# A change to a kernel

A Trainium2 kernel in raw Bass. Each change is traced through the code before it is run; then its result is given, and at the end why.

## The inputs

From the reference program:

~~~python
kernel_name = 'mk_adaln_ffn_d1_seqx_r8_534d3f'
~~~

The reference program's inputs, by name, type and shape:

~~~text
x: float32 [128, 32, 512]
cond_512: float32 [128, 64]
L0_cond_weights: float32 [4, 32, 32, 3]
L0_cond_biases: float32 [4, 32]
L0_cond_mod_w: float32 [4, 32, 64]
L0_cond_mod_b: float32 [4, 32]
L0_ffn_gate_w: float32 [16, 512]
L0_ffn_bias: float32 [16]
L0_ffn_Wg: float32 [16, 256, 512]
L0_ffn_Wu: float32 [16, 256, 512]
L0_ffn_Wd: float32 [16, 512, 256]
L0_ffn_Sg: float32 [256, 512]
L0_ffn_Su: float32 [256, 512]
L0_ffn_Sd: float32 [512, 256]
~~~

## The kernel

This version passes the check below. Parts that the changes do not touch are left out, as marked.

~~~python
from contextlib import ExitStack
import concourse.bass as bass
from concourse import mybir
P = 128
F32 = mybir.dt.float32
F32R = mybir.dt.float32r
BF16 = mybir.dt.bfloat16
I32 = mybir.dt.int32
U32 = mybir.dt.uint32
ALU = mybir.AluOpType
ACT = mybir.ActivationFunctionType
AX_X = mybir.AxisListType.X
def mk_adaln_ffn(nc, x, styleT, cw, cb, modT, mod_b, gateT, ebias, Wup, Wdn, Sup, Sdn, out):
    B, C, L = x.shape
    NL, _, _, K = cw.shape
    SD = styleT.shape[0]
    E, _, HC, I2 = Wup.shape
    I, H = I2 // 2, HC * P
    TOPK = 4
    T = B * C
    G = T // P
    NB = P // C
# ... lines 23 to 26 left out
    COLS = T // P
    PAD = 2 * P
    TAPS = (3, 6, 3, 6)
    TAP0 = (0, 3, 9, 12)
    NT = sum(TAPS)
    UP, SAME, DOWN, SQ = K, K + 1, K + 3, K + 6
    NM = K + 6
    Q = P // C
    W = 2 * L // Q
    SCALE = 1.0 / float(C * K * K) ** 0.5
    assert L == 512 and H == L and C * NB == P and 2 * I == 512 and NL == 4 and K == 3
# ... lines 38 to 43 stand in the diff
    with ExitStack() as ctx:
        def sb(name, shape, dt=F32):
            return ctx.enter_context(nc.sbuf_tensor(name, shape, dt))
        def sem(name):
            return ctx.enter_context(nc.semaphore(name))
        bank = [ctx.enter_context(nc.psum_tensor(f"bank{i}", [P, 512], F32)) for i in range(8)]
        ident = sb("ident", [P, P])
        tri = sb("tri", [P, P], BF16)
        ones = sb("ones", [P, P], BF16)
        iota_e = sb("iota_e", [P, E])
# ... lines 54 to 61 stand in the diff
        wsq = sb("wsq", [P, NL, C, K])
        big = sb("big", [P, NM + 4, Q, C])
        cwt = [sb("cwt_hi", [P, NM, P], F32R), sb("cwt_lo", [P, NM, P], F32R)]
        wsqt = sb("wsqt", [P, NL, P])
        modwt = sb("modwt", [SD, NL, NB, C])
        styt = sb("styt", [SD, B])
        modb = sb("modb", [P, NL])
        cbias = sb("cbias", [P, NL])
        s = sb("s", [P, NL, B])
        s2 = sb("s2", [P, NL, B])
        dv = sb("dv", [P, NL, B])
# ... lines 73 to 79 stand in the diff
        gnat = sb("gnat", [P, HC, E])
        gwt = sb("gwt", [P, HC, 2, E], F32R)
        all_lists = sb("all_lists", [P, E * COLS, 2])
        zrow = sb("zrow", [P, H])
# ... lines 84 to 95 left out
        t2 = sb("t2", [P, NB, W])
        t3 = sb("t3", [P, NB, W])
        t3f = sb("t3f", [P, NB])
        hrow = sb("hrow", [P, 2, NB, L // Q])
        orow = sb("orow", [P, 2, L])
        xt = [sb("xt_hi", [P, 2, HC, P], F32R), sb("xt_lo", [P, 2, HC, P], F32R)]
# ... lines 102 to 128 stand in the diff
        before = sb("before", [P, E + 1, E])
        iota_b = sb("iota_b", [P, E + 1], I32)
# ... lines 131 to 148 left out
        names = ("style_loaded taps_loaded bias_loaded gate_loaded iota_done consts_done dve_step taps_ready mats_ready wsqt_ready "
                 "s_psum diag_t wts_hi wts_lo dem_psum sqrt_done s_ready scales_ready "
                 "raw_loaded w_hi w_lo fill_written "
                 "x_loaded0 x_loaded1 base_loaded0 base_loaded1 x0_hi x0_lo "
# ... lines 153 to 159 stand in the diff
        S = {n: sem(n) for n in names}
        LANDS = {nc.gpsimd.engine: "pool", nc.scalar.engine: "act", nc.vector.engine: "dve", nc.tensor.engine: "pe"}
        def land(eng):
            eng.sem_inc(S[f"landed_{LANDS[eng.engine]}"], 1)
# ... lines 164 to 169 left out
        def lo_passes(pe, dst, terms, last=True):
# ... lines 171 to 177 left out
        def routed(eng, first_job, other_jobs):
# ... lines 179 to 181 left out
            with eng.Fori(0, turns) as p:
                first = eng.value_load(table[0:1, bass.ds(p * 2, 1), 2], min_val=0, max_val=JOBS)
                for u in range(2):
                    i = p * 2 + u
                    def one():
                        at = first_job(i, first, 1 - u)
# ... lines 188 to 198 left out
        def matrices(eng, blocks, copy):
            for q in blocks:
                rows = slice(C * q, C * q + C)
# ... lines 202 to 205 left out
                for at, many, l, back in ((SAME, 2, 2, q + 1), (DOWN, 3, 3, 2 * q)):
                    for m in range(many):
                        lo, hi = max(0, back - Q * m), min(Q, back - Q * m + TAPS[l])
                        if lo < hi:
                            tap = TAP0[l] + Q * m - back
                            r = copy(big[rows, at + m, lo:hi, :], mats[rows, tap + lo:tap + hi])
# ... lines 212 to 217 stand in the diff
            sp.dma_start(modwt[:], modT).then_inc(S["style_loaded"], 16)
            sp.dma_start(styt[:], styleT).then_inc(S["style_loaded"], 16)
            for q in range(Q):
                sp.dma_start(wnat[C * q:C * q + C].rearrange("o l i k -> o l (i k)"),
# ... lines 222 to 225 left out
            sp.dma_start(wdraw[:], Sdn).then_inc(S["raw_loaded"], 16)
            sp.dma_start(xraw[:, 1, :], x_rows[P:2 * P, :]).then_inc(S["x_loaded1"], 16)
# ... lines 228 to 235 stand in the diff
                if not (isinstance(g, int) and g == 0):
                    sp.wait_ge(S["l1_done"], g * 2)
                for q, (plane, src, dst) in enumerate(((1, 0, 1), (0, 0, 0), (1, 0, 0), (0, 1, 0))):
                    n = W - src - dst
                    for b in range(NB):
                        sp.dma_start(x1[C * q:C * q + C, :, b, dst:dst + n].bitcast(F32),
                                     x1p[C * b:C * b + C, :, plane, src:src + n].bitcast(F32)).then_inc(S["x1_stacked"], 16)
# ... lines 243 to 246 left out
            def body(g, par, k, head=False, tail=0):
                if tail < 2:
                    if tail < 1 or g < G - 1:
                        stack(g + 1)
                    if tail < 1 and not (isinstance(g, int) and g == G - 3):
                        sp.wait_ge(S["x0_hi"], g + 2)
                        sp.wait_ge(S["x0_lo"], g + 2)
                        sp.dma_start(xraw[:, 1 - par, :], x_rows[bass.ds(P * (g + 3), P), :]).then_inc(S[f"x_loaded{1 - par}"], 16)
                if not head:
                    sp.wait_ge(S["o_ready"], g)
                    sp.dma_start(out[bass.ds(P * (g - 1), P), :], orow[:, 1 - par, :]).then_inc(S[f"o_written{1 - par}"], 16)
                    if tail < 1:
                        sp.dma_start(xbase[:, 1 - par, :], x_rows[bass.ds(P * (g + 1), P), :]).then_inc(S[f"base_loaded{1 - par}"], 16)
                if tail < 2:
                    sp.wait_ge(S["h_ready"], g + 1)
                    for q in range(Q):
                        sp.dma_start(h_rows[bass.ds(P * g, P), q * (L // Q):(q + 1) * (L // Q)].rearrange("(b c) w -> c b w", b=NB),
                                     hrow[C * q:C * q + C, par]).then_inc(S[f"h_written{par}"], 16)
            def load_expert(number):
                sp.dma_start(wraw[:], Wup[bass.ds(number, 1)].rearrange("a p c i -> p (a c) i")).then_inc(S["raw_loaded"], 16)
                sp.dma_start(wdraw[:], Wdn[bass.ds(number, 1)].rearrange("a p c h -> p (a c) h")).then_inc(S["raw_loaded"], 16)
# ... lines 268 to 272 left out
            with sp.Fori(1, (G - 4) // 2) as it:
                for u in range(2):
                    body(it * 2 + (1 + u), (1 + u) % 2, None)
            body(G - 3, 1, None)
            body(G - 2, 0, None, tail=1)
# ... lines 278 to 285 stand in the diff
            with sp.Fori(0, experts) as i:
                sp.wait_ge(S["w_lo"], (i + 2) * (HC + IC))
                load_expert(sp.value_load(table[0:1, bass.ds(i + 1, 1), 0], min_val=0, max_val=E - 1))
            sp.wait_ge(S["raw_loaded"], (experts + 2) * 32)
            sp.sem_inc(S["landed_sp"], 1)
        @block.gpsimd
# ... lines 292 to 298 stand in the diff
            pool.memset(ones[:], 1.0).then_inc(S["iota_done"], 1)
            pool.wait_ge(S["iota_done"], 7)
            pool.affine_select(out=ident[:], in_=ident[:], compare_op=ALU.not_equal, fill=1.0, base=0,
# ... lines 302 to 321 stand in the diff
            pool.wait_ge(S["h_written1"], 16 * Q * (G // 2))
            def column(i):
                return pool.value_load(table[0:1, bass.ds(i, 1), 1], min_val=0, max_val=(E - 1) * COLS)
            def gather(u):
                pool.indirect_dma_start(out=xg[:, u, :], out_offset=None, in_=h_rows,
                                        in_offset=bass.IndirectOffsetOnAxis(ap=gid[:, u, :], axis=0)).then_inc(S[f"b_gathered{u}"], 16)
# ... lines 328 to 332 left out
            pool.wait_ge(S["o_written0"], 16 * (G // 2))
            pool.wait_ge(S["o_written1"], 16 * (G // 2))
            def add(u):
                pool.indirect_dma_start(out=out, out_offset=bass.IndirectOffsetOnAxis(ap=sid[:, u, :], axis=0),
                                        in_=yb[:, u, :], in_offset=None, compute_op=ALU.add).then_inc(S[f"b_added{u}"], 16)
# ... lines 338 to 349 left out
            def job(j, here, ahead):
                for u in range(2):
                    pool.wait_ge(S[f"b_gathered{u}"], 16 * (j + 1))
                    land(pool)
                    pool.tensor_copy(gid[:, u, :], all_ids[:, bass.ds(ahead + u, 1)]).then_inc(S["gather_id"], 1)
# ... lines 355 to 360 left out
                for u in range(2):
                    pool.tensor_copy(sid_next[:, u, :], all_ids[:, bass.ds(here + u, 1)]).then_inc(S["scatter_id"], 1)
# ... lines 363 to 365 left out
            with pool.Fori(0, experts) as i:
                here, ahead = column(i), column(i + 1)
                first = pool.value_load(table[0:1, bass.ds(i, 1), 2], min_val=0, max_val=JOBS)
                last = pool.value_load(table[0:1, bass.ds(i, 1), 4], min_val=0, max_val=JOBS - 1)
                with pool.If(first < last):
                    with pool.Fori(first, last) as j:
                        at = in_lists((j - first) * 2 + here, 0, E * COLS - 4)
# ... lines 373 to 381 left out
        def _(act):
# ... lines 383 to 388 left out
            for q in range(Q):
                act.dma_start(modb[C * q:C * q + C, :], mod_b.rearrange("l c -> c l"), allow_slow_non_contiguous=True).then_inc(S["bias_loaded"], 16)
                act.dma_start(cbias[C * q:C * q + C, :], cb.rearrange("l c -> c l"), allow_slow_non_contiguous=True).then_inc(S["bias_loaded"], 16)
            act.dma_start(biasrow[:], ebias.rearrange("(a e) -> a e", a=1).broadcast_to([P, E])).then_inc(S["bias_loaded"], 16)
            act.wait_ge(S["taps_ready"], 1)
            matrices(act, range(Q // 2, Q), lambda dst, src: act.activation(dst, src, ACT.Copy)).then_inc(S["mats_ready"], 1)
            for n, (src, at, m) in enumerate(MATRICES):
                act.wait_ge(S["diag_t"], n + 1) if src is not None else act.wait_ge(S["mats_ready"], 2)
                act.activation(cwt[0][:, at:at + m, :].rearrange("p t m -> p (t m)"), of_matrices(src, at, m),
                               ACT.Copy).then_inc(S["wts_hi"], 1)
            def first_in(g, par, k):
                act.wait_ge(S[f"x_loaded{par}"], 16 * (k + 1))
                land(act)
                act.activation(x0[0][:, 1:L + 1], xraw[:, par, :], ACT.Copy, scale=own[:, 0, bass.ds(g, 1)]).then_inc(S["x0_hi"], 1)
            def evac(g, samples, src, dst, l, done):
                for n, b in enumerate(samples):
                    r = act.activation(dst[:, n], src[:, n], ACT.Identity, scale=cA[:, l, bass.ds(g * NB + b, 1)],
                                       bias=cB[:, l, bass.ds(g * NB + b, 1)])
                r.then_inc(done, 1)
            def layer0(g):
                act.wait_ge(S["l0_done"], g + 1)
                if not (isinstance(g, int) and g == 0):
                    act.wait_ge(S["x1_ready"], g * 2)
# ... lines 412 to 418 stand in the diff
                    act.wait_ge(S["xt_t"], g)
                    act.activation(xt[0][:, 0].rearrange("p q (b c) -> p q b c", b=NB),
                                   bank[5][:].rearrange("p (b q c) -> p q b c", b=NB, q=Q), ACT.Copy).then_inc(S["xt_hi"], 1)
                if tail < 1:
                    layer0(g + 1)
                if tail < 2:
                    for ph in range(2):
                        act.wait_ge(S["l1_done"], g * 2 + (ph + 1))
                        if stage:
                            act.wait_ge(S["x2_ready"], g * 4 - 2 + 2 * ph)
# ... lines 429 to 434 left out
                if stage:
# ... lines 436 to 438 left out
                    act.activation(sg[:, 0, :], bank[6][:, 0:I], ACT.Sigmoid).then_inc(S["sg_ready"], 1)
                for ph in range(2):
# ... lines 441 to 443 left out
                    if tail < 2:
                        act.wait_ge(S["l2_done"], g * 2 + (ph + 1))
                        if stage:
                            act.wait_ge(S["x3_ready"], g * 4 - 2 + 2 * ph)
# ... lines 448 to 458 stand in the diff
                        act.wait_ge(S[f"h_written{par}"], k[0] * (16 * Q))
                        act.wait_ge(S["xt_t"], g - 1)
                    land(act)
                    evac(g, range(NB), bank[1][:].rearrange("p (b w) -> p b w", b=NB), hrow[:, par], 3, S["h_ready"])
# ... lines 463 to 470 left out
            layer0(0)
            first_in(1, 1, 0)
# ... lines 473 to 485 stand in the diff
                act.wait_ge(S["b_xt_t"], j * 2 + (u + 1))
                act.activation(xt[0][:, u].rearrange("p c t -> p (c t)"), bank[4 + u][:], ACT.Copy).then_inc(S["b_xt_hi"], 1)
            for u in range(2):
                turned_in(0, u)
            def job(j, ahead, b):
# ... lines 491 to 493 left out
                def gate(u):
                    act.wait_ge(S["b_up"], j * 2 + (u + 1))
                    act.activation(sg[:, u, :], bank[u][:, 0:I], ACT.Sigmoid).then_inc(S["b_sg"], 1)
# ... lines 497 to 517 left out
        def _(dve):
            count = [0]
            def link(ins):
                ins.then_inc(S["dve_step"], 1)
                count[0] += 1
                dve.wait_ge(S["dve_step"], count[0])
            flat = lambda a: a.rearrange("p l i k -> p (l i) k")
            dve.memset(zrow[:], 0.0)
            dve.memset(epsb[:], 1e-8)
            dve.memset(big[:].rearrange("p t b c -> p (t b c)"), 0.0)
            for a in range(2):
                dve.memset(x0[a][:, 0:L + 2:L + 1].bitcast(F32), 0.0)
# ... lines 530 to 536 stand in the diff
                            pad_i[:].rearrange("p (n a) -> p n a", n=1).broadcast_to([P, E * COLS // 2, 2]))
            link(dve.tensor_copy(iota_e[:], iota_ei[:]))
            dve.tensor_copy(tok[:], tok_i[:])
            dve.tensor_scalar(region[:], iota_e[:], float(T), None, ALU.mult)
            link(dve.tensor_scalar(thresh[:], iota_e[:], float(JOB), None, ALU.mult))
# ... lines 542 to 544 left out
            dve.memset(tsum[:], 0.0).then_inc(S["consts_done"], 1)
            def owns(n, a):
                for b in range(NB):
                    rows = slice(C * b, C * b + C)
                    r = dve.tensor_copy(own[rows, n, :], a[rows, 0, :].rearrange("p (g b) -> p g b", b=NB)[:, :, b])
                return r
            dve.wait_ge(S["taps_loaded"], 16 * Q)
# ... lines 552 to 571 left out
            ins = dve.reduce_sum(mats[:, NT:NT + 4, :].rearrange("p l i -> p (l i)"), flat(wsq[:]), AX_X)
            link(ins)
            dve.memset(tsum[:], 0.0).then_inc(S["taps_ready"], 1)
            matrices(dve, range(Q // 2), dve.tensor_copy).then_inc(S["mats_ready"], 1)
            dve.wait_ge(S["s_psum"], 1)
            dve.wait_ge(S["bias_loaded"], 16 * (2 * Q + 1))
# ... lines 578 to 583 left out
            for n, (src, at, m) in enumerate(MATRICES):
                dve.wait_ge(S["wts_hi"], n + 1)
                dve.tensor_tensor(cwt[1][:, at:at + m, :].rearrange("p t m -> p (t m)"), of_matrices(src, at, m),
                                  cwt[0][:, at:at + m, :].rearrange("p t m -> p (t m)").bitcast(F32), ALU.subtract).then_inc(S["wts_lo"], 1)
            def first_in(g, par, k):
                dve.wait_ge(S["x0_hi"], g + 1)
                dve.scalar_tensor_tensor(out=x0[1][:, 1:L + 1], in0=xraw[:, par, :], scalar=own[:, 0, bass.ds(g, 1)],
                                         in1=x0[0][:, 1:L + 1].bitcast(F32), op0=ALU.mult, op1=ALU.subtract).then_inc(S["x0_lo"], 1)
# ... lines 592 to 601 left out
            link(inverse(2))
            stt(out=cA[:, 1, :], in0=s[:, 1, :], scalar=SCALE, in1=s[:, 2, :], op0=ALU.mult, op1=ALU.mult)
            stt(out=cA[:, 2, :], in0=d[:, 2, :], scalar=SCALE, in1=s[:, 3, :], op0=ALU.mult, op1=ALU.mult)
            dve.tensor_scalar(cA[:, 3, :], d[:, 3, :], SCALE, None, ALU.mult)
# ... lines 606 to 612 stand in the diff
            def weights_lo(n, b, c):
                dst = wup[b][1][:, c, :] if c < HC else wdn[b][1][:, c - HC, :]
# ... lines 615 to 618 left out
            base = [count[0], 0, None]
            def step(ins):
                base[1] += 1
                ins.then_inc(S["dve_step"], 1)
                dve.wait_ge(S["dve_step"], base[0] + base[1] if base[2] is None else base[2] + base[1])
            def minus(lo, src, hi):
                return dve.tensor_tensor(lo, src, hi.bitcast(F32), ALU.subtract)
            def layer0(g):
                dve.wait_ge(S["t1_ready"], g + 1)
                if not (isinstance(g, int) and g == 0):
                    dve.wait_ge(S["x1_stacked"], g * (16 * Q * NB))
# ... lines 630 to 649 stand in the diff
                    dve.tensor_tensor(turned(xt[1]), bank[5][:].rearrange("p (b q c) -> p q b c", b=NB, q=Q),
# ... lines 651 to 664 stand in the diff
                if stage:
                    dve.wait_ge(S["sg_ready"], g)
                    step(dve.tensor_tensor(z[:, 0, :], sg[:, 0, :], bank[6][:, 0:I], ALU.mult))
                    dve.tensor_tensor(z[:, 0, :], z[:, 0, :], bank[6][:, I:2 * I], ALU.mult).then_inc(S["z_ready"], 1)
                for ph in range(2):
# ... lines 670 to 673 left out
                    if tail < 2:
                        two = slice(2 * ph, 2 * ph + 2)
# ... lines 676 to 681 left out
                        dve.wait_ge(S["t3_ready"], g * 2 + (ph + 1))
# ... lines 683 to 688 left out
                        dve.wait_ge(S["x3_ready"], g * 4 + (2 * ph + 1))
                        if ph == 1:
                            minus(x3[1][half, 1, :, 0], t3f[half], x3[0][half, 1, :, 0])
# ... lines 692 to 717 stand in the diff
                    dve.wait_ge(S["down_done"], g)
                    dve.wait_ge(S[f"base_loaded{1 - par}"], (k + 1) * 16)
                    if not (early and g < 3):
                        dve.wait_ge(S[f"o_written{1 - par}"], k * 16)
                    dve.tensor_tensor(orow[:, 1 - par, :], xbase[:, 1 - par, :], bank[5][:], ALU.add).then_inc(S["o_ready"], 1)
            assert P * E * COLS == P << 9 and COLS * P == T and P == 1 << 7
            layer0(0)
# ... lines 725 to 742 stand in the diff
            rows = lambda a: a.rearrange("p (a e) -> p a e", a=1).broadcast_to([P, E + 1, E])
            dve.tensor_copy(cnt[:, 1:E], bank[7][:, 1:E])
            link(dve.tensor_scalar(cnt[:, 0:1], bank[7][:, 0:1], 1.0, None, ALU.max))
            link(dve.tensor_tensor(over[:], wide(cnt[:]), thresh[:].rearrange("p (a m) -> p a m", a=1).broadcast_to([P, E, E]), ALU.is_gt))
# ... lines 747 to 780 left out
            dve.memset(tsum[:], 0.0).then_inc(S["b_zt_lo"], 2)
# ... lines 782 to 784 left out
            def job(j, ahead, b, at):
# ... lines 786 to 788 left out
                def glu(u):
                    dve.wait_ge(S["b_sg"], j * 2 + (u + 1))
                    dve.tensor_tensor(z[:, u, :], sg[:, u, :], bank[u][:, 0:I], ALU.mult).then_inc(S["dve_step"], 1)
                    dve.wait_ge(S["dve_step"], j * 2 + (count[0] + u + 1))
                    dve.tensor_tensor(z[:, u, :], z[:, u, :], bank[u][:, I:2 * I], ALU.mult).then_inc(S["b_z"], 1)
# ... lines 794 to 797 left out
                def weighted(u):
                    dve.wait_ge(S["b_down"], j * 2 + (u + 1))
                    dve.wait_ge(S[f"b_added{u}"], 16 * (j + 2))
                    dve.tensor_scalar(yb[:, u, :], bank[6 + u][:], all_lists[:, bass.ds(at + u, 1), 1], None,
                                      ALU.mult).then_inc(S["b_y"], 1)
# ... lines 803 to 815 left out
            def first_job(i, first, b):
                at = dve.value_load(table[0:1, bass.ds(i, 1), 1], min_val=0, max_val=(E - 1) * COLS)
# ... lines 818 to 824 left out
        def _(pe):
# ... lines 826 to 829 left out
            pe.wait_ge(S["iota_done"], 9)
# ... lines 831 to 839 left out
            def up(u, b):
# ... lines 841 to 847 left out
            def layer0(g):
# ... lines 849 to 854 left out
                hi_passes(pe, bank[0][:], same)
                pe.wait_ge(S["x0_lo"], g + 1)
# ... lines 857 to 874 stand in the diff
                        pe.wait_ge(S["o_ready"], g - 1)
                    for c in range(HC):
                        r = pe.transpose(bank[5][:, P * c:P * c + P], hrow[:, 1 - par, c, :], ident[:])
                    r.then_inc(S["xt_t"], 1)
                if tail < 2:
# ... lines 880 to 885 left out
                    for ph in range(2):
# ... lines 887 to 889 left out
                        pe.wait_ge(S["x1_stacked"], (g + 1) * (16 * Q * NB))
                        hi_passes(pe, dst, terms)
                        lo_passes(pe, dst, terms).then_inc(S["l1_done"], 1)
                if stage:
# ... lines 894 to 900 left out
                    lo_passes(pe, bank[6][:], up(0, 0)).then_inc(S["up_done"], 1)
                if tail < 2:
                    if stage:
                        pe.wait_ge(S["t3_ready"], g * 2)
                    for ph in range(2):
# ... lines 906 to 910 left out
                        pe.wait_ge(S["x2_ready"], g * 4 + (2 * ph + 1))
                        if ph == 1:
                            hi_passes(pe, bank[1][:, 0:NB], first)
                        hi_passes(pe, dst, terms)
                        pe.wait_ge(S["x2_ready"], g * 4 + (2 * ph + 2))
                        if ph == 1:
                            lo_passes(pe, bank[1][:, 0:NB], first)
# ... lines 918 to 925 stand in the diff
                        pe.wait_ge(S["t1_ready"], g + 2)
                    elif not (early and g == 1):
                        pe.wait_ge(S["logit_ready"], g - 1)
# ... lines 929 to 939 left out
                if tail < 2:
                    pe.wait_ge(S["t2_ready"], g * 2 + 1)
                    dst = bank[1][:].rearrange("p (b w) -> p b w", b=NB)
                    terms = [columns(DOWN, P, lambda a: x3[a][:, 1, :, 0:W // 2]),
                             columns(DOWN + 1, P, lambda a: x3[a][:, 0, :, 1:W // 2 + 1]),
                             columns(DOWN + 2, P, lambda a: x3[a][:, 1, :, 1:W // 2 + 1])]
                    pe.wait_ge(S["x3_ready"], g * 4 + 3)
                    hi_passes(pe, dst, terms)
# ... lines 948 to 965 stand in the diff
                    pe.wait_ge(S["o_ready"], G)
                else:
# ... lines 968 to 974 left out
            def job(j, ahead, b):
# ... lines 976 to 981 left out
                lo_passes(pe, bank[0][:], up(0, b)).then_inc(S["b_up"], 1)
# ... lines 983 to 987 left out
                lo_passes(pe, bank[1][:], up(1, b)).then_inc(S["b_up"], 1)
# ... lines 989 to 1009 left out
def _laid_out(inputs):
# ... lines 1011 to 1013 left out
    NB = P // x.shape[1]
    E, I, H = Wg.shape
    up = lambda g, u: np.concatenate([g, u], -2).swapaxes(-1, -2).reshape(*g.shape[:-2], P, H // P, 2 * I)
# ... lines 1017 to 1032 left out
def kernel(**inputs):
# ... lines 1034 to 1043 left out
    B, C, L = inputs["x"].shape
# ... lines 1045 to 1048 left out
~~~

## The check

Each version is built for the chip and then run in the instruction-level simulator with its race detector on. The run must end, and the outputs must be finite and agree with the reference within bounds. A version can fail by a data race, a semaphore race, a deadlock, NaN or inf, wrong values, a read of memory that it has not written, or a refusal by the build. The simulator fills memory that was never written with NaN and refuses most reads of bytes that still belong to an earlier tile.

## Change 1, to the kernel above

~~~diff
--- before.py
+++ after.py
@@ -38,6 +38,10 @@
     JOBS = TOPK * T // JOB + E
     BK = (1 / 8, 3 / 8, 3 / 8, 1 / 8)
     UPK = tuple(2 * b for b in BK)
+    R = 4
+    ROUNDS = G // R - 1
+    LAST = R * ROUNDS
+    assert G % R == 0 and R % 2 == 0
     x_rows = x.rearrange("b c l -> (b c) l")
     h_rows = nc.dram_tensor("h_rows", [T + PAD, H], F32, kind="Internal").ap()
     lists = nc.dram_tensor("lists", [P * E * COLS, 2], F32, kind="Internal").ap()
@@ -54,8 +58,8 @@
         iota_ei = sb("iota_ei", [P, E], I32)
         region = sb("region", [P, E])
         thresh = sb("thresh", [P, E])
-        tok = sb("tok", [P, 1])
-        tok_i = sb("tok_i", [P, 1], I32)
+        tok = sb("tok", [P, R])
+        tok_i = sb("tok_i", [P, R], I32)
         pad_i = sb("pad_i", [P, 2], I32)
         wnat = sb("wnat", [P, NL, C, K])
         mats = sb("mats", [P, NT + 4, C])
@@ -73,7 +77,7 @@
         d = sb("d", [P, NL, B])
         cA = sb("cA", [P, NL, B])
         cB = sb("cB", [P, NL, B])
-        edge = sb("edge", [P, B])
+        edge = sb("edge", [P, B, 2])
         own = sb("own", [P, 3, G])
         epsb = sb("epsb", [P, 1])
         biasrow = sb("biasrow", [P, E])
@@ -102,27 +106,26 @@
         sg = sb("sg", [P, 2, I])
         z = sb("z", [P, 2, I])
         zt = [sb("zt_hi", [P, 2, IC, P], F32R), sb("zt_lo", [P, 2, IC, P], F32R)]
-        logit = sb("logit", [P, E])
-        lpart = sb("lpart", [P, E])
-        sig = sb("sig", [P, E])
-        sc = sb("sc", [P, E])
-        top = sb("top", [P, 8])
-        topi = sb("topi", [P, 8], U32)
-        topf = sb("topf", [P, TOPK])
-        tsum = sb("tsum", [P, 1])
-        tsum2 = sb("tsum2", [P, 1])
-        trec = sb("trec", [P, 1])
-        hot = sb("hot", [P, TOPK, E])
-        mask = sb("mask", [P, E], BF16)
-        cum = sb("cum", [P, 2, E], BF16)
-        pos = sb("pos", [P, E])
-        hotpos = sb("hotpos", [P, TOPK, E])
-        key = sb("key", [P, TOPK])
-        key_i = sb("key_i", [P, TOPK], I32)
-        lane_i = sb("lane_i", [P, TOPK], I32)
-        col_i = sb("col_i", [P, TOPK], I32)
-        place = sb("place", [P, 2, TOPK], I32)
-        entry = sb("entry", [P, 2, TOPK, 2])
+        logit = sb("logit", [P, R, E])
+        sig = sb("sig", [P, R, E])
+        sc = sb("sc", [P, R, E])
+        top = sb("top", [P, R, 8])
+        topi = sb("topi", [P, R, 8], U32)
+        topf = sb("topf", [P, R, TOPK])
+        tsum = sb("tsum", [P, R])
+        tsum2 = sb("tsum2", [P, R])
+        trec = sb("trec", [P, R])
+        hot = sb("hot", [P, R, TOPK, E])
+        mask = sb("mask", [P, R + 1, E], BF16)
+        msum = sb("msum", [P, E], BF16)
+        pos = sb("pos", [P, R, E])
+        hotpos = sb("hotpos", [P, R, TOPK, E])
+        key = sb("key", [P, R, TOPK])
+        key_i = sb("key_i", [P, R, TOPK], I32)
+        lane_i = sb("lane_i", [P, R, TOPK], I32)
+        col_i = sb("col_i", [P, R, TOPK], I32)
+        place = sb("place", [P, 3, R, TOPK], I32)
+        entry = sb("entry", [P, 3, R, TOPK, 2])
         cnt = sb("cnt", [P, E])
         over = sb("over", [P, E, E])
         njobs = sb("njobs", [P, E])
@@ -153,7 +156,7 @@
                  "l0_done l1_done l2_done l3_done t1_ready t2_ready t3_ready h_ready "
                  "x1_ready x1_stacked x2_ready x3_ready xt_t xt_hi xt_lo up_done sg_ready z_ready "
                  "logits_done sig_ready mask_ready prefix_done place_ready zt_t zt_hi zt_lo down_done "
-                 "o_ready h_written0 h_written1 o_written0 o_written1 scattered0 scattered1 "
+                 "o_ready h_written0 h_written1 o_written0 o_written1 scattered scattered0 scattered1 "
                  "lists_loaded count_done table_ready ids_ready logit_ready "
                  "gather_id b_gathered0 b_gathered1 b_xt_t b_xt_hi b_xt_lo b_up b_sg b_z b_zt_t b_zt_hi b_zt_lo "
                  "b_down b_y scatter_id b_added0 b_added1 landed_pool landed_act landed_dve landed_pe landed_sp").split()
@@ -212,6 +215,10 @@
             return r
         def of_matrices(src, at, m):
             return big[:, at:at + m].rearrange("p t q c -> p (t q c)") if src is None else bank[src][:, 0:m * P]
+        def scored(g, u):
+            if isinstance(g, int):
+                return 1 if g > LAST else R if g >= R and g % R == 0 else 0
+            return R if u == 0 else 0
         block = ctx.enter_context(nc.Block())
         @block.sync
         def _(sp):
@@ -228,8 +235,7 @@
             for g in range(2):
                 sp.dma_start(xbase[:, g, :], x_rows[P * g:P * g + P, :]).then_inc(S[f"base_loaded{g}"], 16)
             sp.wait_ge(S["consts_done"], 1)
-            for n in range(PAD // P):
-                sp.dma_start(h_rows[T + P * n:T + P * n + P, :], zrow[:]).then_inc(S["fill_written"], 16)
+            sp.dma_start(h_rows[T:T + P, :], zrow[:]).then_inc(S["fill_written"], 16)
             sp.dma_start(lists.rearrange("(p n) w -> p n w", p=P), all_lists[:]).then_inc(S["fill_written"], 16)
             def stack(g):
                 sp.wait_ge(S["x1_ready"], g * 2 + 2)
@@ -278,8 +284,9 @@
             sp.dma_start(xbase[:, 1, :], x_rows[P * (G - 1):P * G, :]).then_inc(S["base_loaded1"], 16)
             body(G - 1, 1, None, tail=1)
             body(G, 0, None, tail=2)
-            sp.wait_ge(S["scattered0"], 16 * TOPK * (G // 2))
-            sp.wait_ge(S["scattered1"], 16 * TOPK * (G // 2))
+            sp.wait_ge(S["scattered"], 16 * TOPK * R * ROUNDS + 16)
+            for par in range(2):
+                sp.wait_ge(S[f"scattered{par}"], 16 * TOPK * (R // 2))
             sp.dma_start(all_lists[:], lists.rearrange("(p n) w -> p n w", p=P)).then_inc(S["lists_loaded"], 16)
             sp.wait_ge(S["table_ready"], 1)
             experts = sp.value_load(meta[0:1, 1:2], min_val=1, max_val=E)
@@ -292,7 +299,7 @@
         def _(pool):
             pool.iota(iota_ei[:], pattern=[[1, E]], base=0, channel_multiplier=0).then_inc(S["iota_done"], 1)
             pool.iota(iota_b[:], pattern=[[1, E + 1]], base=0, channel_multiplier=0).then_inc(S["iota_done"], 1)
-            pool.iota(tok_i[:], pattern=[[0, 1]], base=0, channel_multiplier=1).then_inc(S["iota_done"], 1)
+            pool.iota(tok_i[:], pattern=[[P, R]], base=0, channel_multiplier=1).then_inc(S["iota_done"], 1)
             pool.iota(pad_i[:], pattern=[[P, 2]], base=T, channel_multiplier=1).then_inc(S["iota_done"], 1)
             pool.memset(ident[:], 0.0).then_inc(S["iota_done"], 1)
             pool.memset(tri[:], 1.0).then_inc(S["iota_done"], 1)
@@ -302,20 +309,23 @@
                                pattern=[[-1, P]], channel_multiplier=1).then_inc(S["iota_done"], 1)
             pool.affine_select(out=tri[:], in_=tri[:], compare_op=ALU.is_gt, fill=0.0, base=0,
                                pattern=[[1, P]], channel_multiplier=-1).then_inc(S["iota_done"], 1)
-            pool.wait_ge(S["fill_written"], 16 * (PAD // P + 1))
+            pool.wait_ge(S["fill_written"], 16 * 2)
+            pool.dma_start(h_rows[T + P:T + 2 * P, :], zrow[:]).then_inc(S["scattered"], 16)
             assert PAD // P == 2
             for n in range(PAD // P):
                 pool.dma_start(out[T + P * n:T + P * n + P, :], zrow[:]).then_inc(S[f"b_added{n}"], 16)
-            def scatter(g, par):
-                pool.wait_ge(S["place_ready"], g + 1)
+            def scatter(number, home, groups, done):
+                pool.wait_ge(S["place_ready"], number)
                 land(pool)
-                for k in range(TOPK):
-                    pool.indirect_dma_start(
-                        out=lists, out_offset=bass.IndirectOffsetOnAxis(ap=place[:, par, k:k + 1], axis=0),
-                        in_=entry[:, par, k, :], in_offset=None).then_inc(S[f"scattered{par}"], 16)
-            with pool.Fori(0, G // 2) as it:
-                for u in range(2):
-                    scatter(it * 2 + u, u)
+                for r in range(groups):
+                    for k in range(TOPK):
+                        pool.indirect_dma_start(
+                            out=lists, out_offset=bass.IndirectOffsetOnAxis(ap=place[:, home, r, k:k + 1], axis=0),
+                            in_=entry[:, home, r, k, :], in_offset=None).then_inc(S[done], 16)
+            with pool.Fori(0, ROUNDS) as it:
+                scatter(it + 1, 2, R, "scattered")
+            for r in range(R):
+                scatter(ROUNDS + r + 1, r % 2, 1, f"scattered{r % 2}")
             pool.wait_ge(S["table_ready"], 1)
             pool.wait_ge(S["ids_ready"], 1)
             pool.wait_ge(S["h_written0"], 16 * Q * (G // 2))
@@ -412,7 +422,7 @@
                 land(act)
                 act.activation(t1[:], bank[0][:].rearrange("p (w two) -> p two w", two=2), ACT.Identity,
                                scale=own[:, 1, bass.ds(g, 1)], bias=own[:, 2, bass.ds(g, 1)]).then_inc(S["t1_ready"], 1)
-            def body(g, par, k, tail=0):
+            def body(g, u, par, k, tail=0):
                 early = isinstance(g, int)
                 stage = not (early and g == 0)
                 if stage:
@@ -448,11 +458,10 @@
                         land(act)
                         evac(g, (2 * ph, 2 * ph + 1), bank[3 + ph][:].rearrange("p (b w) -> p b w", b=2),
                              t3[:, 2 * ph:2 * ph + 2, :], 2, S["t3_ready"])
-                if stage:
+                many = scored(g, u)
+                if many:
                     act.wait_ge(S["logit_ready"], g)
-                    if not (early and g == 1):
-                        act.wait_ge(S["mask_ready"], g - 1)
-                    act.activation(sig[:], logit[:], ACT.Sigmoid).then_inc(S["sig_ready"], 1)
+                    act.activation(sig[:, 0:many], logit[:, 0:many], ACT.Sigmoid).then_inc(S["sig_ready"], 1)
                 if tail < 2:
                     act.wait_ge(S["l3_done"], g + 1)
                     if not (early and g < 2):
@@ -473,13 +482,13 @@
             for c in range(HC + IC):
                 weights_hi(0, 0, c)
             act.wait_ge(S["scales_ready"], 2)
-            for g in range(3):
-                body(g, g % 2, (g // 2, (g + 1) // 2))
-            with act.Fori(0, (G - 6) // 2) as it:
-                body(it * 2 + 3, 1, (it + 1, it + 2))
-                body(it * 2 + 4, 0, (it + 2, it + 2))
-            for g in range(G - 3, G + 1):
-                body(g, g % 2, (g // 2, (g + 1) // 2), tail=max(0, g - G + 2))
+            for g in range(R):
+                body(g, 0, g % 2, (g // 2, (g + 1) // 2))
+            with act.Fori(0, ROUNDS - 1) as it:
+                for u in range(R):
+                    body(it * R + (R + u), u, u % 2, (it * (R // 2) + (R + u) // 2, it * (R // 2) + (R + u + 1) // 2))
+            for g in range(LAST, G + 1):
+                body(g, 0, g % 2, (g // 2, (g + 1) // 2), tail=max(0, g - G + 2))
             for c in range(HC + IC):
                 weights_hi(1, 1, c)
             def turned_in(j, u):
@@ -530,7 +539,8 @@
                 dve.memset(x1[:, a, :, 0:W:W - 1].bitcast(F32), 0.0)
                 dve.memset(x2[a][:, :, W:W + 2].bitcast(F32), 0.0)
                 dve.memset(x3[a][:, 1, :, 0:1].bitcast(F32), 0.0)
-            link(dve.memset(cum[:].rearrange("p a e -> p (a e)"), 0.0))
+            dve.memset(edge[:].rearrange("p b w -> p (b w)"), 0.0)
+            link(dve.memset(mask[:, R, :], 0.0))
             dve.wait_ge(S["iota_done"], 9)
             link(dve.memset(all_lists[:].rearrange("p n w -> p (n w)"), 0.0))
             dve.tensor_copy(all_lists[:, :, 0].rearrange("p (n a) -> p n a", a=2),
@@ -606,7 +616,10 @@
             dve.tensor_scalar(cB[:, 1, :], s[:, 2, :], cbias[:, 1:2], sum(UPK), ALU.mult, ALU.mult)
             dve.tensor_scalar(cB[:, 2, :], s[:, 3, :], cbias[:, 2:3], None, ALU.mult)
             dve.tensor_scalar(cB[:, 3, :], ones[:, 0:B], cbias[:, 3:4], None, ALU.mult)
-            link(dve.tensor_scalar(edge[:], s[:, 2, :], cbias[:, 1:2], -UPK[0], ALU.mult, ALU.mult))
+            for q, w in ((0, 0), (Q - 1, 1)):
+                rows = slice(C * q, C * q + C)
+                r = dve.tensor_scalar(edge[rows, :, w], s[rows, 2, :], cbias[rows, 1:2], -UPK[0], ALU.mult, ALU.mult)
+            link(r)
             dve.memset(tsum[:], 0.0).then_inc(S["scales_ready"], 1)
             dve.wait_ge(S["wts_hi"], len(MATRICES) + 1)
             dve.tensor_tensor(gwt[:, :, 1, :], gnat[:], gwt[:, :, 0, :].bitcast(F32), ALU.subtract).then_inc(S["wts_lo"], 1)
@@ -630,20 +643,53 @@
                 dve.tensor_copy(x1p[:, 0], t1[:]).then_inc(S["x1_ready"], 1)
                 dve.wait_ge(S["x1_ready"], g * 2 + 1)
                 minus(x1p[:, 1], t1[:], x1p[:, 0]).then_inc(S["x1_ready"], 1)
-            def body(g, par, k, tail=0):
+            across = lambda a, n: a.rearrange("p r (a e) -> p r a e", a=1).broadcast_to([P, a.shape[1], n, a.shape[2]])
+            every = lambda a, n: a.rearrange("p (a e) -> p a e", a=1).broadcast_to([P, n, a.shape[1]])
+            def choose(number, many):
+                dve.wait_ge(S["sig_ready"], number)
+                step(dve.tensor_tensor(sc[:, 0:many], sig[:, 0:many], every(biasrow[:], many), ALU.add))
+                land(dve)
+                for r in range(many):
+                    ins = dve.max(top[:, r], sc[:, r])
+                step(ins)
+                dve.reduce_sum(tsum[:, 0:many], top[:, 0:many, 0:TOPK], AX_X)
+                for r in range(many):
+                    ins = dve.max_index(topi[:, r], top[:, r], sc[:, r])
+                step(ins)
+            def mark(home, scatters, many):
+                step(dve.tensor_copy(topf[:, 0:many], topi[:, 0:many, 0:TOPK]))
+                dve.tensor_scalar(tsum2[:, 0:many], tsum[:, 0:many], 1e-20, None, ALU.add)
+                step(dve.tensor_tensor(hot[:, 0:many].rearrange("p r k e -> p (r k) e"), every(iota_e[:], many * TOPK),
+                                       topf[:, 0:many].rearrange("p r (k a) -> p (r k) a", a=1).broadcast_to([P, many * TOPK, E]), ALU.is_equal))
+                dve.reciprocal(trec[:, 0:many], tsum2[:, 0:many])
+                with nc.allow_low_precision(reason="zeros and ones"):
+                    dve.reduce_sum(mask[:, 0:many], hot[:, 0:many].rearrange("p r k e -> p r e k"), AX_X).then_inc(S["mask_ready"], 1)
+                if scatters is not None:
+                    dve.wait_ge(S[scatters[0]], scatters[1])
+                step(dve.tensor_copy(entry[:, home, 0:many, :, 0], tok[:, 0:many].rearrange("p (r a) -> p r a", a=1).broadcast_to([P, many, TOPK])))
+                dve.tensor_tensor(entry[:, home, 0:many, :, 1], top[:, 0:many, 0:TOPK],
+                                       trec[:, 0:many].rearrange("p (r a) -> p r a", a=1).broadcast_to([P, many, TOPK]), ALU.mult)
+                dve.tensor_scalar(tok[:], tok[:], float(P * many), None, ALU.add)
+            def settle(number, home, many):
+                dve.wait_ge(S["prefix_done"], number)
+                with nc.allow_low_precision(reason="counts up to the number of groups"):
+                    if many == R:
+                        step(dve.reduce_sum(msum[:], mask[:, 0:R].rearrange("p r e -> p e r"), AX_X))
+                        dve.tensor_tensor(mask[:, R, :], mask[:, R, :], msum[:], ALU.add)
+                    else:
+                        dve.tensor_tensor(mask[:, R, :], mask[:, R, :], mask[:, 0, :], ALU.add)
+                step(dve.tensor_tensor(pos[:, 0:many], bank[7][:, 0:many * E].rearrange("p (r e) -> p r e", r=many),
+                                       every(region[:], many), ALU.add))
+                step(dve.tensor_tensor(hotpos[:, 0:many], hot[:, 0:many], across(pos[:, 0:many], TOPK), ALU.mult))
+                step(dve.reduce_sum(key[:, 0:many], hotpos[:, 0:many], AX_X))
+                step(dve.tensor_copy(key_i[:, 0:many], key[:, 0:many]))
+                dve.tensor_scalar(lane_i[:, 0:many], key_i[:, 0:many], P - 1, 9, ALU.bitwise_and, ALU.logical_shift_left)
+                step(dve.tensor_scalar(col_i[:, 0:many], key_i[:, 0:many], 7, None, ALU.logical_shift_right))
+                land(dve)
+                dve.tensor_tensor(place[:, home, 0:many], lane_i[:, 0:many], col_i[:, 0:many], ALU.add).then_inc(S["place_ready"], 1)
+            def body(g, it, u, par, k, tail=0):
                 early = isinstance(g, int)
                 stage = tail < 3 and not (early and g == 0)
-                if not (early and g < 2):
-                    dve.wait_ge(S["prefix_done"], g - 1)
-                    dve.tensor_tensor(cum[:, 1 - par, :], cum[:, par, :], mask[:], ALU.add)
-                    step(dve.tensor_tensor(pos[:], bank[7][:, 0:E], region[:], ALU.add))
-                    step(dve.tensor_tensor(hotpos[:], hot[:], pos[:].rearrange("p (a e) -> p a e", a=1).broadcast_to([P, TOPK, E]), ALU.mult))
-                    step(dve.reduce_sum(key[:], hotpos[:], AX_X))
-                    step(dve.tensor_copy(key_i[:], key[:]))
-                    dve.tensor_scalar(lane_i[:], key_i[:], P - 1, 9, ALU.bitwise_and, ALU.logical_shift_left)
-                    step(dve.tensor_scalar(col_i[:], key_i[:], 7, None, ALU.logical_shift_right))
-                    land(dve)
-                    dve.tensor_tensor(place[:, par, :], lane_i[:], col_i[:], ALU.add).then_inc(S["place_ready"], 1)
                 if stage:
                     dve.wait_ge(S["xt_hi"], g)
                     turned = lambda a: a[:, 0].rearrange("p q (b c) -> p q b c", b=NB)
@@ -651,14 +697,17 @@
                                       turned(xt[0]).bitcast(F32), ALU.subtract).then_inc(S["xt_lo"], 1)
                 if tail < 1:
                     layer0(g + 1)
+                if early and g > LAST:
+                    last = g - LAST
+                    settle(ROUNDS + last - 1, *((2, R) if last == 1 else (last % 2, 1)))
+                elif not early and u == 2:
+                    settle(it + 1, 2, R)
                 if tail < 2:
                     for ph in range(2):
                         dve.wait_ge(S["t2_ready"], g * 2 + (ph + 1))
                         two = slice(2 * ph, 2 * ph + 2)
-                        for q, w in ((0, 0), (Q - 1, W - 1)):
-                            at = t2[C * q:C * q + C, two, w]
-                            r = dve.tensor_tensor(at, at, edge[C * q:C * q + C, bass.ds(g * NB + 2 * ph, 2)], ALU.add)
-                        step(r)
+                        ends = t2[:, two, 0:W:W - 1]
+                        step(dve.tensor_tensor(ends, ends, edge[:, bass.ds(g * NB + 2 * ph, 2), :], ALU.add))
                         dve.tensor_copy(x2[0][:, two, 0:W], t2[:, two, :]).then_inc(S["x2_ready"], 1)
                         dve.wait_ge(S["x2_ready"], g * 4 + (2 * ph + 1))
                         minus(x2[1][:, two, 0:W], t2[:, two, :], x2[0][:, two, 0:W]).then_inc(S["x2_ready"], 1)
@@ -692,26 +741,20 @@
                         minus(planes[1], turned, planes[0]).then_inc(S["x3_ready"], 1)
                 if stage:
                     dve.wait_ge(S["logits_done"], g)
-                    step(dve.tensor_copy(lpart[:], bank[0][:, E:2 * E]))
-                    dve.tensor_tensor(logit[:], bank[0][:, 0:E], lpart[:], ALU.add).then_inc(S["logit_ready"], 1)
-                    dve.wait_ge(S["sig_ready"], g)
-                    step(dve.tensor_tensor(sc[:], sig[:], biasrow[:], ALU.add))
-                    land(dve)
-                    step(dve.max(top[:], sc[:]))
-                    dve.reduce_sum(tsum[:], top[:, 0:TOPK], AX_X)
-                    step(dve.max_index(topi[:], top[:], sc[:]))
-                    dve.tensor_scalar(tsum2[:], tsum[:], 1e-20, None, ALU.add)
-                    step(dve.tensor_copy(topf[:], topi[:, 0:TOPK]))
-                    dve.reciprocal(trec[:], tsum2[:])
-                    step(dve.tensor_tensor(hot[:], iota_e[:].rearrange("p (a e) -> p a e", a=1).broadcast_to([P, TOPK, E]),
-                                           topf[:].rearrange("p (k a) -> p k a", a=1).broadcast_to([P, TOPK, E]), ALU.is_equal))
-                    with nc.allow_low_precision(reason="zeros and ones"):
-                        dve.reduce_sum(mask[:], hot[:].rearrange("p k e -> p e k"), AX_X).then_inc(S["mask_ready"], 1)
-                    if not (early and g < 3):
-                        dve.wait_ge(S[f"scattered{1 - par}"], k * (16 * TOPK))
-                    dve.tensor_scalar(entry[:, 1 - par, :, 1], top[:, 0:TOPK], trec[:], None, ALU.mult)
-                    step(dve.tensor_copy(entry[:, 1 - par, :, 0], tok[:].broadcast_to([P, TOPK])))
-                    dve.tensor_scalar(tok[:], tok[:], float(P), None, ALU.add)
+                    seat = (g - 1) % R if early else (u - 1) % R
+                    dve.reduce_sum(logit[:, 0 if early and g > LAST else seat], bank[0][:, 0:2 * E].rearrange("p (a e) -> p e a", a=2),
+                                   AX_X).then_inc(S["logit_ready"], 1)
+                if stage and early and g >= LAST:
+                    last = g - LAST
+                    choose(ROUNDS + last, 1 if last else R)
+                    if last:
+                        mark((last - 1) % 2, (f"scattered{(last - 1) % 2}", 16 * TOPK) if last > 2 else None, 1)
+                    else:
+                        mark(2, ("scattered", 16 * TOPK * R * (ROUNDS - 1) + 16), R)
+                elif not early and u == 0:
+                    choose(it + 1, R)
+                elif not early and u == 1:
+                    mark(2, ("scattered", it * (16 * TOPK * R) + 16), R)
                 if tail < 1 and not (early and g == G - 2):
                     first_in(g + 2, par, None)
                 if stage:
@@ -725,18 +768,18 @@
             first_in(1, 1, None)
             for c in range(HC + IC):
                 weights_lo(0, 0, c)
-            for g in range(3):
-                body(g, g % 2, (g - 1) // 2)
+            for g in range(R):
+                body(g, None, 0, g % 2, (g - 1) // 2)
             start, base[1] = base[0] + base[1], 0
-            per_group = 19
-            with dve.Fori(0, (G - 6) // 2) as it:
-                base[2] = it * (2 * per_group) + start
-                body(it * 2 + 3, 1, it + 1)
-                assert base[1] == per_group, base[1]
-                body(it * 2 + 4, 0, it + 1)
-            base[:] = [start + (G - 6) * per_group, 0, None]
-            for g in range(G - 3, G + 2):
-                body(g, g % 2, (g - 1) // 2, tail=max(0, g - G + 2))
+            per_turn = 40
+            with dve.Fori(0, ROUNDS - 1) as it:
+                base[2] = it * per_turn + start
+                for u in range(R):
+                    body(it * R + (R + u), it, u, u % 2, it * (R // 2) + (R + u - 1) // 2)
+            assert base[1] == per_turn, base[1]
+            base[:] = [start + (ROUNDS - 1) * per_turn, 0, None]
+            for g in range(LAST, G + 2):
+                body(g, None, 0, g % 2, (g - 1) // 2, tail=max(0, g - G + 2))
             count[0] = base[0] + base[1]
             dve.wait_ge(S["count_done"], 1)
             wide = lambda a: a.rearrange("p (i a) -> p i a", a=1).broadcast_to([P, a.shape[1], E])
@@ -857,18 +900,28 @@
                 lo_passes(pe, bank[0][:], same).then_inc(S["l0_done"], 1)
             def columns(m, rows, data):
                 return [w[0:rows, m, :] for w in cwt], [data(a) for a in range(2)], True
-            def body(g, par, tail=0):
+            def body(g, it, u, tail=0):
                 early = isinstance(g, int)
                 stage = tail < 3 and not (early and g == 0)
+                par = u % 2
+                many, number = 0, None
+                if early and g > LAST:
+                    many, number = R if g == LAST + 1 else 1, ROUNDS + g - LAST - 1
+                elif not early and u == 2:
+                    many, number = R, it + 1
                 if tail < 1:
                     if not (early and g < 2):
                         pe.wait_ge(S["logit_ready"], g - 1)
                     layer0(g + 1)
-                if not (early and g < 2):
-                    pe.wait_ge(S["mask_ready"], g - 1)
+                if many:
+                    pe.wait_ge(S["mask_ready"], number)
                     pe.wait_ge(S["zt_lo"], g - 1)
-                    pe.matmul(bank[7][:, 0:E], tri[:], mask[:], start=True, stop=False)
-                    pe.matmul(bank[7][:, 0:E], ones[:], cum[:, par, :], start=False, stop=True).then_inc(S["prefix_done"], 1)
+                    pe.matmul(bank[7][:, 0:many * E], tri[:], mask[:, 0:many], start=True, stop=False)
+                    for r in range(many):
+                        if r:
+                            pe.matmul(bank[7][:, r * E:many * E], ones[:], mask[:, 0:many - r], start=False, stop=False)
+                        ins = pe.matmul(bank[7][:, r * E:r * E + E], ones[:], mask[:, R], start=False, stop=r == many - 1)
+                    ins.then_inc(S["prefix_done"], 1)
                 if stage:
                     pe.wait_ge(S["h_ready"], g)
                     if not (early and g == 1):
@@ -918,8 +971,8 @@
                         lo_passes(pe, dst, terms).then_inc(S["l2_done"], 1)
                 if stage:
                     pe.wait_ge(S["z_ready"], g)
-                    if not (early and g == 1):
-                        pe.wait_ge(S["place_ready"], g - 1)
+                    if many:
+                        pe.wait_ge(S["place_ready"], number)
                     turn_z(0, bank[7]).then_inc(S["zt_t"], 1)
                 if stage:
                     if tail < 1:
@@ -948,18 +1001,15 @@
                     pe.wait_ge(S["x3_ready"], g * 4 + 4)
                     lo_passes(pe, dst, terms).then_inc(S["l3_done"], 1)
             layer0(0)
-            for g in range(3):
-                body(g, g % 2)
-            with pe.Fori(0, (G - 6) // 2) as it:
-                body(it * 2 + 3, 1)
-                body(it * 2 + 4, 0)
-            body(G - 3, 1)
-            body(G - 2, 0)
-            body(G - 1, 1, tail=1)
-            body(G, 0, tail=2)
-            body(G + 1, 1, tail=3)
-            pe.wait_ge(S["place_ready"], G)
-            pe.matmul(bank[7][:, 0:E], ones[:], cum[:, G % 2, :], start=True, stop=True).then_inc(S["count_done"], 1)
+            for g in range(R):
+                body(g, None, g)
+            with pe.Fori(0, ROUNDS - 1) as it:
+                for u in range(R):
+                    body(it * R + (R + u), it, u)
+            for g in range(LAST, G + 2):
+                body(g, None, g, tail=max(0, g - G + 2))
+            pe.wait_ge(S["place_ready"], ROUNDS + R)
+            pe.matmul(bank[7][:, 0:E], ones[:], mask[:, R], start=True, stop=True).then_inc(S["count_done"], 1)
             def turn_in(j, u):
                 pe.wait_ge(S[f"b_gathered{u}"], 16 * (j + 1))
                 if isinstance(j, int):
~~~

### Trace

1. Hunks in order.
- Constants: `R = 4`, `ROUNDS = G // R - 1`, `LAST = R * ROUNDS`.
- `tok`, `tok_i` become [P, R]; `edge` becomes [P, B, 2].
- The router buffers gain an R axis. `lpart` and `cum` go. `mask` has R+1 planes, `msum` is new, `place` and `entry` have three homes.
- A semaphore `scattered` and a helper `scored` are added.
- SP: one pad fill of `h_rows` moves to the Pool queue, and the final scatter waits change.
- Pool: `tok_i` iota, the pad DMA, and scatters by round.
- ACT: Sigmoid only when `scored`; loops by R.
- DVE: memsets, `edge` build, `choose`/`mark`/`settle`, `per_turn = 40`.
- PE: batched prefix in bank 7, waits only when `many`, and the final count from `mask[:, R]`.

2. Sizes. The printed assert `P * E * COLS == P << 9` gives E*G = 512, since COLS = G. The prefix writes `bank[7][:, 0:many * E]`, at most 4E fp32 columns, which fits 512 for E up to 128. The samples `2*ph, 2*ph+1` cover NB = 4, so C = 32, Q = 4, W = 256. `t2[:, two, 0:W:W - 1]` names columns 0 and 255, shape [P,2,2], equal to `edge[:, bass.ds(...,2), :]`.

3. Are the unused edge entries defined? `dve.memset(edge...)` zeroes everything. Then rows 0:32 of plane 0 and 96:128 of plane 1 are written and linked. Before, only q=0 at w=0 and q=Q-1 at w=W-1 were added, and the remaining partitions now get zero. Same values.

4. Does the DVE step count match? The old 19 per group comprised 5 in the position chain, 2 edge, 1 for z, 7 in the choice (lpart, sc, max, max_index, topf, hot, entry), hence 4 in unprinted lines. The new common part is 7 per body, 28 per turn. `choose` has 3, `mark` 3, `settle` with R has 6 (msum, pos, hotpos, key, key_i, col_i). 28 + 12 = 40, as asserted. `base[1]` is not reset inside the turn, and `base[2] = it * per_turn + start`.

5. Logit seats. Prologue g=1,2,3 write seats 0,1,2; turn it=0, u=0 (g=4) writes `(0-1)%4 = 3`. ACT at g=4 has `scored` = R and waits `logit_ready` 4, so all seats are present. At u=1 seat 0 is overwritten: is ACT still reading? DVE has already passed `choose(it + 1, R)` with its wait on `sig_ready`. At LAST the seat is 3; beyond it seat 0, and each `choose` waits for `sig_ready` ROUNDS+last, last = 1..4, matching ACT's four single Sigmoids for g = LAST+1..G. `sig` is rewritten only after later `logit_ready` increments, which follow the stepped read of `sig`.

6. The logit sum reads `bank[0][:, 0:2 * E]` as [P,E,2] into [P,E]: one PSUM input, legal under the Trainium skill's PSUM page. PE reuses bank 0 after `logit_ready` g-1, which the reduce increments.

7. Mask numbering. Loop: `mark` at u=1, prefix at u=2 waiting `mask_ready` it+1, `settle(it+1)` at u=2. LAST: `mark` gives ROUNDS; PE at LAST+1 waits ROUNDS; g=LAST+2..G+1 wait ROUNDS+1..ROUNDS+4. DVE settles ROUNDS at LAST+1, then singles at LAST+2..G+1. Homes: `mark` at last=1 uses 0, `settle` at last=2 uses 0; last=2 uses 1, last=3 settles 1. They agree. `mask` and `mask[:, R]` are written only after `prefix_done`, so PE's reads are over.

8. Prefix arithmetic. tri over all groups starts the bank with `start=True` on every column used. For r=1..3 the ones matmul adds `mask[:, 0:many - r]` to columns from r*E, so group j receives masks 0..j-1; then `mask[:, R]` adds the history to each group. Every later matmul lands on set bits, so it adds. `mask[:, R]` gains msum afterwards; counts up to G are exact in BF16. `mask[:, 0:many]` is 3-D against a 2-D output of the same element count; the Trainium skill does not say that this is refused.

9. Token ids. iota [[P,R]] gives p + 128r; each `mark` adds `P * many`. After ROUNDS rounds column 0 is p + P*LAST, the first single group, then +128 each. Correct.

10. `entry` and `place` reuse. At it=0 `mark` waits `scattered` 16, the Pool pad DMA alone; the first scatter is issued only after `place_ready` 1, later than that wait. At it=1 it waits 16*4*4+16 = 272, everything issued so far. So could mixed DMA increments meet the value early? No: each wait demands the full total issued, which the DMA page of the Trainium skill asks for. Singles: last=3 and 4 wait 64 on `scattered0`/`scattered1`, the one earlier round each. SP's final waits are 256*ROUNDS+16 and 128 each; Pool issues exactly that.

11. Pad DMA. Pool waits `fill_written` 32: the h_rows half and lists. `zrow` was set before `consts_done`, which SP waited on. The gathers read pads after `ids_ready`, which follows `lists_loaded`, which follows SP's wait on `scattered`. Closed.

12. Removed waits. PE no longer waits `zt_lo` g-1 each body, so may `turn_z(0, bank[7])` overwrite bank 7 while being read? It waits `z_ready` g; DVE wrote that z after its body g-1, which contained zt_lo (in unprinted lines), and zt_lo needs zt_hi. Settle's bank 7 read is covered by `place_ready` when `many`. ACT no longer waits `logit_ready` every body, so the `sg` rewrite rests on bank 6's `up_done` g, which PE increments after waiting `z_ready` g-1; its ACT-side wait is in unprinted lines.

13. Same-engine chains on DVE. `trec` and `tsum2` are each followed by a stepped instruction before being read; the loops of max and max_index step their last member, and the Trainium skill calls the Vector queue strict FIFO. The last `entry` product is followed by many stepped instructions before `place_ready`. `hotpos` uses three free dims, as the passing `turned` subtraction does.

14. Deadlock? DVE's settle at u=2 follows its layer0(g+1); PE's prefix follows PE's layer0(g+1) and needs only DVE results of body g-1. PE's `place_ready` wait comes after that settle. Pool needs nothing later. At G+1 PE waits `zt_lo` G, made in body G.

15. Final count: PE waits `place_ready` ROUNDS+R, after the last update of `mask[:, R]`. Par arguments: R is even, so `u % 2` equals g % 2, and k = it*2 + (R+u-1)//2 equals (g-1)//2.

16. Weighing: every count and order printed agrees. The riskiest new access is the rewrite of `entry[:, 2]` while scatters read it, closed by `dve.wait_ge(S[scatters[0]], scatters[1])` with the full total. Residual doubt lies in the 3-D matmul operand, SBUF growth of a few KiB that cannot be totalled, and unprinted lines. The forecast is a pass.

Verdict before the run: it passes the check (chance of passing: 84 in 100).

### Result

The version passed the check. It also gave the right result on a Trainium2 chip.

## Why change 1 passed

A near version deadlocked:

~~~text
DeadlockException: Deadlock detected!
simulate(): machine quiescent with 8 timeline(s) still parked — deadlock:
  The program has branches, so an instruction said to be still to come may never run.
  Core 0: DVE is stuck at I-3521 (TensorTensor, kernel.py:650): sig_ready (Sem147) is 11 and must be >= 12. Everything found on this core that adds to it has run; ACT I-1993 (Activation, kernel.py:464) is the last in program order.
  Core 0: PE is stuck at I-5357 (EventSemaphore, just before kernel.py:1020): w_lo (Sem120) is 6 and must be >= 12. DVE I-3578 (TensorTensor, kernel.py:631) would add 1, but comes 39 instructions after I-3521, where DVE is stuck; 17 more instructions would add to it.
[cut]
~~~

From that version to this one:

~~~diff
--- before.py
+++ after.py
@@ -745,5 +745,5 @@
                     dve.reduce_sum(logit[:, 0 if early and g > LAST else seat], bank[0][:, 0:2 * E].rearrange("p (a e) -> p e a", a=2),
                                    AX_X).then_inc(S["logit_ready"], 1)
-                if early and g >= LAST:
+                if stage and early and g >= LAST:
                     last = g - LAST
                     choose(ROUNDS + last, 1 if last else R)
~~~

The easiest place to break is the end of the DVE loop `for g in range(LAST, G + 2)`, one trip longer than ACT's `range(LAST, G + 1)`. In the last trip, g = G + 1, `settle` must still run for the final group, but nothing is left to choose.

The message gives ROUNDS: ACT adds one to `sig_ready` in each of the ROUNDS - 1 loop turns, once at g = LAST and once for each of LAST+1..G. That is ROUNDS + 4 = 11, so ROUNDS = 7, LAST = 28 and G = 32. DVE's `choose` waits for 1..6 in the loop, 7 at LAST and 8..11 at g = 29..32.

At g = 33 tail is 3, so `stage` is false, and `if stage and early and g >= LAST:` skips the block. The near version lacks `stage` there: last = 5 calls `choose(12, 1)`, whose first line waits for `sig_ready` 12. The message reports exactly that: DVE at a TensorTensor, 11 where 12 is needed, with every increment found already run. PE's wait on `w_lo` (6 of 12) is a consequence, since the missing increments come later on the stuck DVE.

The rule comes from the code and the message: a wait may not ask for more than its producer's trips supply.

The trace in hindsight. The forecast was right. Step 5 decided it: four single Sigmoids for g = LAST+1..G match waits ROUNDS+1..ROUNDS+4, that is 8..11. It did not say that DVE makes a further trip at G + 1, nor quote the `stage` that keeps `choose` out of it. Step 16 named the `entry` rewrite as riskiest instead.

Steps 4, 7, 8, 10 and 15 recount correctly: 40 steps per turn, 272 at it = 1, 128 for each of SP's waits on `scattered0` and `scattered1`.

Step 12 on `sg` and step 11 on `ids_ready` after `lists_loaded` rest on left-out lines. The pass settles that the build accepts the 3-D mask operand and that the buffers fit.

To carry over. When producer and consumer loops on different engines are re-cut into rounds with a peeled tail, count the increments and the highest value waited for in the drain trip that only one of them runs, and find the guard that keeps the wait out of it.
